# A change to a kernel

A Trainium2 kernel in raw Bass. Each change is traced through the code before it is run; then its result is given, and at the end why.

## The inputs

The reference program's inputs, by name, type and shape:

~~~text
L0_attn_x: float32 [4, 4096, 512]
L0_attn_w_in: float32 [1024, 512]
L0_attn_b_in: float32 [1024]
L0_attn_w_dt: float32 [512, 512]
L0_attn_b_dt: float32 [512]
L0_attn_A_log: float32 [512, 16]
L0_attn_w_B: float32 [16, 512]
L0_attn_b_B: float32 [16]
L0_attn_w_C: float32 [16, 512]
L0_attn_b_C: float32 [16]
L0_attn_D: float32 [512]
L0_attn_w_out: float32 [512, 512]
L0_attn_b_out: float32 [512]
L0_attn_gamma: float32 [512]
L0_attn_beta: float32 [512]
L0_ffn_Win: float32 [512, 64]
L0_ffn_bin_: float32 [64]
L0_ffn_W1: float32 [64, 16]
L0_ffn_b1: float32 [64, 16]
L0_ffn_W2: float32 [64, 16]
L0_ffn_b2: float32 [64]
L0_ffn_Wout: float32 [64, 512]
L0_ffn_bout: float32 [512]
L0_c: float32 [4, 512]
L0_wmod: float32 [512, 3072]
~~~

## The kernel

This version passes the check below. Parts that the changes do not touch are left out, as marked.

~~~python
def build_program(nc, ap, B, L, D, N, M, INNER):
    import concourse.bass as bass
    from concourse import mybir
    from contextlib import ExitStack
    f32 = mybir.dt.float32
    f32r = mybir.dt.float32r
    ALU = mybir.AluOpType
    ACT = mybir.ActivationFunctionType
    T = 128
    P = 128
    KD = D // P
    NB = L // T
    U = 64
    SU = T // U
    UNITS = KD * SU
    G = T // 32
    HN = N // 2
    J = INNER // 2
    EPS = 1e-5
    ctx = ExitStack()
    with ctx:
        def sb(name, shape, dt=f32):
            return ctx.enter_context(nc.sbuf_tensor(name, shape, dt))
        def pb(name, shape):
            return ctx.enter_context(nc.psum_tensor(name, shape, f32))
        def sem(name):
            return ctx.enter_context(nc.semaphore(name))
# ... lines 28 to 42 left out
        b_cb = sb("b_cb_col", [2 * N, 1])
        neg_a = sb("neg_a", [P, KD, N])
        w1 = sb("w1", [P, J])
        b1 = sb("b1", [P, J])
# ... lines 47 to 63 left out
        v_t = u_t = sb("v_t", [P, KD, T])
        dt_t = sb("dt_t", [P, 2, KD, T])
        u_hi = sb("u_hi", [P, D], f32r)
        u_lo = sb("u_lo", [P, D], f32r)
        u_st = sb("u_st", [P, G, D], f32r)
        cb_t = sb("cb_t", [2 * N, T])
        c_st = sb("c_st", [2 * 32, T], f32r)
        b_st = sb("b_st", [P, G, N], f32r)
        b_dg = sb("b_dg", [P, 2, G, N, 32], f32r)
        c_bc = sb("c_bc", [P, 2, N, T])
        decay = sb("decay", [P, KD, SU, N, U])
        dec0 = sb("dec0", [P, 2, SU, N])
        carry = sb("carry", [P, N])
        hs = sb("hs", [P, 4, N, U])
        state = sb("state", [P, KD, N])
        pr = sb("pr", [P, 2, N, T])
        yx = sb("yx", [P, T])
        xn2 = sb("xn2", [P, D])
        h2_t = sb("h2_t", [P, KD, T])
        rel = sb("rel", [P, J, T])
        t1 = rel[:, 0:D // T, :].rearrange("p a b -> p (a b)")
# ... lines 85 to 89 left out
        idle = sb("idle", [P, 1])
        work = decay[:, :, :, :, :].rearrange("p a b c d -> p (a b c d)")
        wm4 = work[:, 0:KD * 4 * D].rearrange("p (k n) -> p k n", k=KD)
        wmg = work[:, 0:KD * 2 * D].rearrange("p (k n) -> p k n", k=KD)
        row = lambda n: work[:, (2 * KD + n) * D:(2 * KD + n + 1) * D]
        gamma_b, beta_b, wout_b, bout_b, sign, gate_a, gate_b = (row(n) for n in range(7))
        c_rep = row(7).rearrange("p (k n) -> p k n", k=KD)
        b_out = x_res[0:1, 0, :]
        bout_g = sign[64:65]
        b_ps = pb("b_ps", [P, 2, N * U])
        dn = [pb(f"dense{n}", [P, 512]) for n in range(3)]
        pre_ps = dn[2]
        c_bank = [dn[n] for n in (0, 0, 1, 0)]
        small = pb("small", [P, T])
        y_ps = s_ps = small[:, :]
        cb_ps = small[0:2 * N, :]
        bst_ps = small[:, 0:G * N]
        Q = 16
        N_WEIGHTS = 4 + 5 * 2 + 6
        once = """w_loaded b2_loaded wm_loaded wmg_loaded rows_loaded const_zeroed const_masks sel_copied
        neg_done scal_done c_exp c_one c_rcp silu_c mods_ps mods_done c_rep_done gates_ps sign_done gate_done
        bhi_split batch_ready""".split()
        per_block = {
            "SP": dict(ust_loaded_0=2 * G * Q, ust_loaded_1=2 * G * Q),
            "Pool": dict(u_done=1, xres_done=1, prod_done=UNITS, tg_done=1, x1_done=1),
            "PE": dict(xt_ps=1, xs_ps=1, v_ps=1, u_ps=1, z_ps=1, cb_made=1, bst_made=1, cbc_ps=4,
                       b_ps_done=UNITS, y_ps_done=KD, ust_free=1, res_ps=1, pre_made=1, x2t_ps=1, s_made=1,
                       g_made=1, out_ps=1),
            "ACT": dict(lv0_done=1, lv1_done=1, lv2_done=1, rstd0_done=1, rstd1_done=1, rstd2_done=1,
                        h_done=KD, ab_done=1, ev_done=1, lnv_done=1, uhi_done=1, az_done=1, ez_done=1, lz_done=1,
                        sig_done=1, cb_done=1, cbc_done=4, dec_done=2 * KD, h2_done=KD, rel_done=J),
            "DVE": dict(st0_done=1, st1_done=1, st2_done=1, mv0_done=1, mv1_done=1, mv2_done=1, xn_done=1,
                        xs_done=1, v_done=1, dt_done=1, ulo_done=1, z_done=1, mz_done=1, sz_done=1, chi_done=1,
                        clo_done=1, brep_done=1, bhi_done=1, blo_done=2, bdg_done=1, dec0_done=KD,
                        dec_zeroed=KD, carry_done=UNITS, b_fixed=UNITS, scan_done=UNITS, state_saved=KD,
                        pair_done=KD, yx_done=KD, yz_done=KD, t1_done=1, xn2_done=1, gm_done=1, out_done=1),
        }
        S = {n: sem(n) for n in once + [n for names in per_block.values() for n in names]}
        x_loaded = [sem("x_loaded_even"), sem("x_loaded_odd")]
        stored = [sem("stored_even"), sem("stored_odd")]
        FIRST = 4
        def count_up(eng, name):
            for n, v in per_block[name].items():
                eng.sem_inc(S[n], FIRST * v)
        def x_count(k, p):
            return k * (Q // 2) + (Q - p * (Q // 2))
        def batches(eng, start, part, after_scans=None):
            with eng.Fori(0, B) as batch:
                start(batch)
                k = batch * NB + FIRST
                for m, on in ((-2, "e"), (-1, "ef"), (0, "efs"), (1, "efsb")):
                    part(k + m, m % 2, on)
                with eng.Fori(0, (NB - 4) // 2) as pair:
                    for m in (2, 3):
                        part(k + pair * 2 + m, m % 2, "efsbc")
                for m, on in ((-2, "fsbc"), (-1, "sbc"), (0, "bc"), (1, "c")):
                    part(k + (NB + m), m % 2, on)
                    if after_scans and m == -1:
                        after_scans(k + NB)
        blk = ctx.enter_context(nc.Block(no_gpsimd_drain=True))
        @blk.sync
        def _(sp):
# ... lines 152 to 155 left out
            def load(dst, src):
                sp.dma_start(dst, src).then_inc(S["w_loaded"], Q)
# ... lines 158 to 171 left out
            load(b_cb[:, :], ap["b_cb"].rearrange("(p a) -> p a", a=1))
            load(neg_a[:, :, :], ap["A_log_c"])
            sp.wait_ge(S["const_zeroed"], 7)
            sp.dma_start(b2[0:M, :], ap["b2"].rearrange("(p a) -> p a", a=1)).then_inc(S["b2_loaded"], Q)
# ... lines 176 to 181 left out
            def load_x(k, p):
                sp.dma_start(x_in[:, p, :], ap["x"][bass.ds((k - FIRST) * T, T), :]).then_inc(x_loaded[p], Q)
            def load_gates():
                for n, v in enumerate((2, 5)):
                    sp.dma_start(wmg[:, :, n * D:(n + 1) * D],
                                 ap["wmod"][:, v * D:(v + 1) * D].rearrange("(k p) n -> p k n", p=P)
                                 ).then_inc(S["wmg_loaded"], Q)
                for dst, src in ((gamma_b, "gamma"), (beta_b, "beta"), (bout_b, "bout")):
                    sp.dma_start(dst, ap[src].rearrange("(a n) -> a n", a=1).to_broadcast([P, D])
                                 ).then_inc(S["rows_loaded"], Q)
                for h in range(2):
                    sp.dma_start(wout_b[h * M:(h + 1) * M, :], ap["Wout"]).then_inc(S["rows_loaded"], Q)
            def start(batch):
                k = batch * NB + FIRST
                load_x(k, 0)
                load_x(k + 1, 1)
            def part(s, p, on):
                f, c, e = s + 1, s - 2, s + 2
                if "c" in on:
                    sp.wait_ge(S["out_done"], c + 1)
                    sp.dma_start(ap["out"][bass.ds((c - FIRST) * T, T), :], x_res[:, p, :]).then_inc(stored[p], Q)
                if "s" in on and "e" in on:
                    sp.wait_ge(S["xres_done"], s + 1)
                    load_x(e, p)
                if "f" in on:
                    sp.wait_ge(S["ust_free"], f + 1)
                    for half in range(SU):
                        for quad, (src, done) in enumerate(((u_hi, "uhi_done"), (u_hi, "uhi_done"),
                                                            (u_lo, "ulo_done"), (u_lo, "ulo_done"))):
                            if half == 0:
                                sp.wait_ge(S[done], f + 1)
                            for g in range(half * G // SU, (half + 1) * G // SU):
                                sp.dma_start(u_st[32 * quad:32 * quad + 32, g, :].bitcast(f32),
                                             src[32 * g:32 * g + 32, :].bitcast(f32)
                                             ).then_inc(S[f"ust_loaded_{half}"], Q)
            def after_scans(k):
                sp.wait_ge(S["scan_done"], k * UNITS)
                load_gates()
            load_gates()
# ... lines 221 to 226 left out
        def _(gp):
# ... lines 228 to 233 left out
            def select(view, base, pattern, n):
                gp.affine_select(out=view, in_=view, compare_op=ALU.not_equal, fill=1.0, base=base,
                                 pattern=pattern, channel_multiplier=1).then_inc(S["const_masks"], 1)
                gp.wait_ge(S["const_masks"], n)
# ... lines 238 to 243 left out
            def start(batch):
                gp.wait_ge(S["batch_ready"], batch + 1)
            def part(s, p, on):
                f, b, q = s + 1, s - 1, 1 - p
                for u in range(UNITS):
                    j, half = u // SU, u % SU
                    if u == 5 and "f" in on:
                        gp.wait_ge(S["dt_done"], f + 1)
                        gp.wait_ge(S["u_ps"], f)
                        gp.tensor_tensor(u_t[:, :, :], dt_t[:, q, :, :], xs_t[:, q, :, :], ALU.mult
                                         ).then_inc(S["u_done"], 1)
                    if u == 5 and "b" in on:
                        gp.wait_ge(S["t1_done"], b + 1)
                        gp.tensor_tensor(t1, t1, gain[:, :], ALU.mult).then_inc(S["tg_done"], 1)
                        gp.wait_ge(S["tg_done"], b + 1)
                        gp.tensor_tensor(x_res[:, q, :], x_res[:, q, :], t1, ALU.add
                                         ).then_inc(S["x1_done"], 1)
                    if "s" in on:
                        gp.wait_ge(S["scan_done"], s * UNITS + (u + 1))
                        if u == 0:
                            gp.wait_ge(S["cbc_done"], s * 4 + 4)
                        if half == 0:
                            gp.wait_ge(S["y_ps_done"], s * KD + (j - 1))
                        gp.tensor_tensor(pr[:, j % 2, :, half * U:(half + 1) * U], hs[:, u % 4, :, :],
                                         c_bc[:, p, :, half * U:(half + 1) * U], ALU.mult
                                         ).then_inc(S["prod_done"], 1)
# ... lines 270 to 276 left out
        def _(pe):
# ... lines 278 to 289 left out
            def start(batch):
                pe.wait_ge(S["c_rep_done"], batch + 1)
                pe.wait_ge(S["wmg_loaded"], batch * (2 * Q) + 2 * Q)
                pe.wait_ge(S["out_done"], batch * NB + FIRST)
                for n in range(2):
                    for j in range(KD):
                        last = mm(dn[n][:, :], c_rep[:, j, :], wmg[:, j, n * D:(n + 1) * D],
                                  start=(j == 0), stop=(j == KD - 1))
                last.then_inc(S["gates_ps"], 1)
                pe.wait_ge(S["batch_ready"], batch + 1)
            def scan_input(s, p, u):
                j, half = u // SU, u % SU
                if u == 0:
                    pe.wait_ge(S["bdg_done"], s + 1)
                if u < SU:
                    pe.wait_ge(S[f"ust_loaded_{half}"], s * (2 * G * Q) + 2 * G * Q)
                pe.wait_ge(S["scan_done"], s * UNITS + (u - 1))
                for g in range(2):
                    for h in range(2):
# ... lines 309 to 313 left out
            def sum_states(s, j):
                pe.wait_ge(S["pair_done"], s * KD + (j + 1))
                pe.wait_ge(S["yx_done"], s * KD + j)
                for n in range(HN):
                    last = mm(y_ps, ident[:, :], pr[:, j % 2, n, :], start=(n == 0),
                              stop=(n == HN - 1))
                last.then_inc(S["y_ps_done"], 1)
            def broadcast_c(f, part4):
                pe.wait_ge(S["clo_done"], f + 1)
                for n in range(4):
                    if part4 == 1 and n == 1:
                        last.then_inc(S["ust_free"], 1)
                    last = mm(c_bank[part4][:, n * T:(n + 1) * T], sel_c[:, 4 * part4 + n, :], c_st[:, :],
                              start=True, stop=True)
                last.then_inc(S["cbc_ps"], 1)
            def transpose4(dst, src, ready):
                for j in range(KD):
                    last = nc.tensor.transpose(dst[:, j * P:(j + 1) * P], src[:, j * P:(j + 1) * P], ident[:, :])
                last.then_inc(ready, 1)
            def project(dst, w, col, src, ready):
                for m in range(KD):
                    for j in range(KD):
                        last = mm(dst[:, m * T:(m + 1) * T], w[:, j, col + m * P:col + (m + 1) * P], src[:, j, :],
                                  start=(j == 0), stop=(j == KD - 1))
                last.then_inc(ready, 1)
            def part(s, p, on):
                f, b, c, q = s + 1, s - 1, s - 2, 1 - p
                small_read = lambda name, v: pe.wait_ge(S[name], v)
                for u in range(UNITS):
                    if u == 0:
                        if "s" in on:
                            scan_input(s, p, 0)
                        if "c" in on:
# ... lines 347 to 349 left out
                            for j in range(KD):
                                last = mm(s_ps, win2[:, j, :], h2_t[:, j, :], start=(j == 0), stop=(j == KD - 1))
                            last.then_inc(S["s_made"], 1)
                        if "f" in on:
# ... lines 354 to 377 left out
                    if u == 2:
# ... lines 379 to 381 left out
                        if "f" in on:
                            pe.wait_ge(S["h_done"], f * KD + KD)
                            project(dn[0], w_in, 0, h_t[:, q, :, :], S["xs_ps"])
                        if "c" in on:
# ... lines 386 to 389 left out
                    if u == 3:
                        if "f" in on:
                            small_read("yx_done", f * KD - KD)
                            pe.wait_ge(S["xs_done"], f + 1)
                            for j in range(KD):
                                last = mm(cb_ps, w_cb[:, j, :], xs_t[:, q, j, :], start=(j == 0),
                                          stop=(j == KD - 1))
                            last.then_inc(S["cb_made"], 1)
# ... lines 398 to 405 left out
                    if u == 4:
# ... lines 407 to 414 left out
                        if "f" in on:
                            if "s" in on:
                                small_read("yx_done", s * KD + 1)
                            pe.wait_ge(S["brep_done"], f + 1)
                            for g in range(G):
                                last = mm(bst_ps[:, g * N:(g + 1) * N],
# ... lines 421 to 423 left out
                    if u == 5:
# ... lines 425 to 435 left out
                        if "s" in on:
                            if "f" in on:
                                small_read("blo_done", f * 2 + 2)
                            sum_states(s, 1)
                    if u == 6:
# ... lines 441 to 458 left out
        def _(act):
            count_up(act, "ACT")
            A = nc.scalar.activation
            nc.scalar.preload_act_table_set("natural_log_exp_and_others")
            act.wait_ge(S["c_exp"], Q)
            A(c_tmp[:, :, :], c_t[:, :, :], ACT.Exp, scale=-1.0).then_inc(S["c_exp"], 1)
            act.wait_ge(S["w_loaded"], Q * N_WEIGHTS)
            A(neg_a[:, :, :], neg_a[:, :, :], ACT.Exp).then_inc(S["neg_done"], 1)
            def start(batch):
                act.wait_ge(S["scal_done"], 1)
                act.wait_ge(S["batch_ready"], batch + 1)
            def decays(k, p, j, h):
                if h == 0:
                    if j == 0:
                        act.wait_ge(S["dt_done"], k + 1)
                    act.wait_ge(S["scan_done"], k * UNITS + (SU * (j + 1) - UNITS))
                for n in range(h * HN, (h + 1) * HN):
                    last = A(decay[:, j, :, n, :], dt_t[:, p, j, :].rearrange("p (s t) -> p s t", s=SU), ACT.Exp,
                             scale=neg_a[:, j, n:n + 1])
                last.then_inc(S["dec_done"], 1)
            def inv_std(n, k):
                act.wait_ge(S[f"mv{n}_done"], k + 1)
                A(lv[n][:, :], mv[n][:, 1:2], ACT.Ln, bias=eps[:, :]).then_inc(S[f"lv{n}_done"], 1)
                act.wait_ge(S[f"lv{n}_done"], k + 1)
                A(rstd[n][:, :], lv[n][:, :], ACT.Exp, scale=-0.5).then_inc(S[f"rstd{n}_done"], 1)
            def modulate(dst, psum, done, scale, shift_):
                for j in range(KD):
                    A(dst[:, j, :], psum[:, j * T:(j + 1) * T], ACT.Identity, scale=mod[:, scale + j:scale + j + 1],
                      bias=mod[:, shift_ + j:shift_ + j + 1]).then_inc(done, 1)
            def copy_c(f, q, part4):
                act.wait_ge(S["cbc_ps"], f * 4 + (part4 + 1))
                A(c_bc[:, q, 4 * part4:4 * part4 + 4, :], c_bank[part4][:, :].rearrange("p (n t) -> p n t", n=4),
                  ACT.Copy).then_inc(S["cbc_done"], 1)
            def part(s, p, on):
                f, b, c, e, q = s + 1, s - 1, s - 2, s + 2, 1 - p
                for u in range(UNITS):
                    if u == 0 and "c" in on:
                        act.wait_ge(S["s_made"], c + 1)
                        act.wait_ge(S["g_made"], c)
                        act.wait_ge(S["x1_done"], c + 1)
                        for j in range(J):
                            A(rel[:, j, :], s_ps, ACT.Relu, scale=w1[:, j:j + 1], bias=b1[:, j:j + 1]
                              ).then_inc(S["rel_done"], 1)
                    if u == 0 and "f" in on:
                        act.wait_ge(S["xt_ps"], f + 1)
                        act.wait_ge(S["res_ps"], f - 1)
                        modulate(h_t[:, q, :, :], dn[0], S["h_done"], KD, 0)
                    if "s" in on:
                        for half_tile in {0: (3,), 1: (4,), 2: (5,), 3: (6,), 4: (7,)}.get(u, ()):
                            decays(s, p, half_tile // 2, half_tile % 2)
                    if u == 3 and "f" in on:
                        act.wait_ge(S["cb_made"], f + 1)
                        act.wait_ge(S["brep_done"], f)
                        A(cb_t[:, :], cb_ps, ACT.Identity, bias=b_cb[:, :]).then_inc(S["cb_done"], 1)
                    if u == 2 and "s" in on:
                        act.wait_ge(S["z_done"], s + 1)
                        act.wait_ge(S["dt_done"], s + 1)
                        A(ez[:, :, :], sz_t[:, p, :, :], ACT.Abs).then_inc(S["az_done"], 1)
                        act.wait_ge(S["az_done"], s + 1)
                        A(ez[:, :, :], ez[:, :, :], ACT.Exp, scale=-1.0).then_inc(S["ez_done"], 1)
                        act.wait_ge(S["ez_done"], s + 1)
                        A(ez[:, :, :], ez[:, :, :], ACT.Ln, bias=1.0).then_inc(S["lz_done"], 1)
                    if u == 3 and "s" in on:
                        act.wait_ge(S["mz_done"], s + 1)
                        A(ez[:, :, :], ez[:, :, :], ACT.Exp).then_inc(S["sig_done"], 1)
                    if u == 4 and "f" in on:
                        act.wait_ge(S["v_done"], f + 1)
                        act.wait_ge(S["sz_done"], f)
                        A(ev[:, :, :], v_t[:, :, :], ACT.Abs).then_inc(S["ab_done"], 1)
                        act.wait_ge(S["ab_done"], f + 1)
                        A(ev[:, :, :], ev[:, :, :], ACT.Exp, scale=-1.0).then_inc(S["ev_done"], 1)
                        act.wait_ge(S["ev_done"], f + 1)
                        A(ev[:, :, :], ev[:, :, :], ACT.Ln, bias=1.0).then_inc(S["lnv_done"], 1)
                    if u == 5 and "f" in on:
                        decays(f, q, 0, 0)
                    if u == 5 and "b" in on:
                        inv_std(1, b)
                    if u == 5 and "f" in on:
                        act.wait_ge(S["prod_done"], f * UNITS - UNITS)
                        copy_c(f, q, 0)
                        act.wait_ge(S["ust_loaded_1"], f * (2 * G * Q))
                        act.wait_ge(S["u_ps"], f + 1)
                        A(u_hi[:, :], dn[1][:, :], ACT.Copy).then_inc(S["uhi_done"], 1)
                    if u == 6:
                        if "f" in on:
# ... lines 544 to 546 left out
                            inv_std(2, b)
                        if "e" in on:
                            inv_std(0, e)
                        if "f" in on:
                            decays(f, q, 0, 1)
                    if u == 7 and "b" in on:
                        act.wait_ge(S["x2t_ps"], b + 1)
                        act.wait_ge(S["s_made"], b)
                        modulate(h2_t, pre_ps, S["h2_done"], 3 * KD, 2 * KD)
                    if u == 7 and "f" in on:
                        decays(f, q, 1, 0)
            batches(act, start, part)
        @blk.vector
        def _(dve):
            count_up(dve, "DVE")
            V = nc.vector
            dve.wait_ge(S["const_masks"], 8)
            V.tensor_copy(sel_c[:, :, :], work[0:64, 0:N * P].rearrange("p (n c) -> p n c", n=N)
                          ).then_inc(S["sel_copied"], 1)
            V.memset(eps[:, :], EPS)
# ... lines 567 to 570 left out
            dve.wait_ge(S["c_rcp"], 1)
            V.tensor_tensor(c_t[:, :, :], c_t[:, :, :], c_tmp[:, :, :], ALU.mult).then_inc(S["silu_c"], 1)
            dve.wait_ge(S["neg_done"], 1)
            V.tensor_scalar(neg_a[:, :, :], neg_a[:, :, :], -1.0, None, ALU.mult)
            dve.wait_ge(S["w_loaded"], Q * N_WEIGHTS)
            dve.wait_ge(S["b2_loaded"], Q)
            V.scalar_tensor_tensor(b1[:, :], w1[:, :], bin2[:, :], b1[:, :], ALU.mult, ALU.add
                                   ).then_inc(S["scal_done"], 1)
            for j in range(J):
                V.tensor_scalar(w2_dg[:, j, :], ident[:, :], w2[:, j:j + 1], None, ALU.mult)
            V.tensor_copy(bias_rows[0:1, :], b_out).then_inc(S["bhi_split"], 1)
            dve.wait_ge(S["bhi_split"], 1)
# ... lines 583 to 589 left out
            def start(batch):
# ... lines 591 to 594 left out
                V.tensor_copy(mod[:, :], mod_all[:, :, bass.ds(batch, 1)].rearrange("p m b -> p (m b)"))
                V.memset(state[:, :, :], 0.0)
                dve.wait_ge(S["rows_loaded"], batch * (5 * Q) + 5 * Q)
                dve.wait_ge(S["gates_ps"], batch + 1)
                for n, gate in enumerate((gate_a, gate_b)):
                    V.tensor_scalar(sign, dn[n][:, :], 0.0, 2.0, ALU.is_ge, ALU.mult).then_inc(S["sign_done"], 1)
                    dve.wait_ge(S["sign_done"], batch * 6 + (3 * n + 1))
                    V.tensor_scalar(sign, sign, -1.0, None, ALU.add).then_inc(S["sign_done"], 1)
                    dve.wait_ge(S["sign_done"], batch * 6 + (3 * n + 2))
                    V.tensor_tensor(gate, sign, dn[n][:, :], ALU.mult).then_inc(S["sign_done"], 1)
                    dve.wait_ge(S["sign_done"], batch * 6 + (3 * n + 3))
                    V.scalar_tensor_tensor(gate, gate, 0.25, sign, ALU.max, ALU.mult).then_inc(S["gate_done"], 1)
                    dve.wait_ge(S["gate_done"], batch * 2 + (n + 1))
                V.tensor_tensor(gain[:, :], gate_a, gamma_b, ALU.mult)
                V.tensor_tensor(shift[:, :], gate_a, beta_b, ALU.mult)
                V.tensor_tensor(wout_g[:, :], gate_b, wout_b, ALU.mult)
                V.tensor_tensor(bout_g, gate_b[64:65, :], bout_b[64:65, :], ALU.mult
                                ).then_inc(S["bhi_split"], 1)
                dve.wait_ge(S["bhi_split"], batch * 2 + 2)
                V.tensor_copy(bias_rows[64:65, :], bout_g).then_inc(S["bhi_split"], 1)
                dve.wait_ge(S["bhi_split"], batch * 2 + 3)
                V.tensor_tensor(bias_rows[96:97, :], bout_g, bias_rows[64:65, :].bitcast(f32), ALU.subtract
                                ).then_inc(S["batch_ready"], 1)
                dve.wait_ge(S["batch_ready"], batch + 1)
            def set_aside(s, j):
                dve.wait_ge(S["dec_done"], s * (2 * KD) + (2 * j + 2))
                V.tensor_copy(dec0[:, j % 2, :, :], decay[:, j, :, :, 0]).then_inc(S["dec0_done"], 1)
            def zero(s, j):
                dve.wait_ge(S["dec0_done"], s * KD + (j + 1))
                V.memset(decay[:, j, :, :, 0], 0.0).then_inc(S["dec_zeroed"], 1)
            def carry_in(s, u):
                j, half = u // SU, u % SU
                if half == 0:
                    dve.wait_ge(S["dec0_done"], s * KD + (j + 1))
                    dve.wait_ge(S["state_saved"], s * KD + (j + 1 - KD))
                    before = state[:, j, :]
                else:
                    before = hs[:, (u - 1) % 4, :, U - 1]
                    dve.wait_ge(S["scan_done"], s * UNITS + u)
                V.tensor_tensor(carry[:, :], dec0[:, j % 2, half, :], before, ALU.mult).then_inc(S["carry_done"], 1)
            def add_carry(s, u):
                dve.wait_ge(S["carry_done"], s * UNITS + (u + 1))
                dve.wait_ge(S["b_ps_done"], s * UNITS + (u + 1))
                heads = b_ps[:, u % 2, :].rearrange("p (n t) -> p n t", t=U)[:, :, 0]
                V.tensor_tensor(heads, heads, carry[:, :], ALU.add).then_inc(S["b_fixed"], 1)
            def scan(s, u):
                j, half = u // SU, u % SU
                dve.wait_ge(S["b_fixed"], s * UNITS + (u + 1))
                dve.wait_ge(S["dec_zeroed"], s * KD + (j + 1))
                dve.wait_ge(S["prod_done"], s * UNITS + (u - 3))
                V.tensor_tensor_scan(hs[:, u % 4, :, :].rearrange("p n t -> p (n t)"),
                                     decay[:, j, half, :, :].rearrange("p n t -> p (n t)"), b_ps[:, u % 2, :], 0.0,
                                     ALU.mult, ALU.add).then_inc(S["scan_done"], 1)
            def save_state(s, j):
                last = SU * j + SU - 1
                dve.wait_ge(S["scan_done"], s * UNITS + (last + 1))
                V.tensor_copy(state[:, j, :], hs[:, last % 4, :, U - 1]).then_inc(S["state_saved"], 1)
            def add_pairs(s, j):
                dve.wait_ge(S["prod_done"], s * UNITS + SU * (j + 1))
                V.tensor_tensor(pr[:, j % 2, 0:HN, :], pr[:, j % 2, 0:HN, :], pr[:, j % 2, HN:N, :], ALU.add
                                ).then_inc(S["pair_done"], 1)
            def skip_y(s, p, j):
                dve.wait_ge(S["yz_done"], s * KD + j)
                dve.wait_ge(S["y_ps_done"], s * KD + (j + 1))
                V.scalar_tensor_tensor(yx[:, :], xs_t[:, p, j, :], d_skip[:, j:j + 1], y_ps,
                                       ALU.mult, ALU.add).then_inc(S["yx_done"], 1)
            def gate_y(s, p, j):
                dve.wait_ge(S["yx_done"], s * KD + (j + 1))
                V.tensor_tensor(sz_t[:, p, j, :], sz_t[:, p, j, :], yx[:, :], ALU.mult).then_inc(S["yz_done"], 1)
            def moments(n, k, src):
                V.bn_stats(st[n][:, :], src).then_inc(S[f"st{n}_done"], 1)
                dve.wait_ge(S[f"st{n}_done"], k + 1)
                V.memset(idle[:, :], 0.0)
                V.bn_aggr(mv[n][:, :], st[n][:, :]).then_inc(S[f"mv{n}_done"], 1)
            def normalize(n, k, dst, src, done):
                dve.wait_ge(S[f"rstd{n}_done"], k + 1)
                V.tensor_scalar(dst, src, mv[n][:, 0:1], rstd[n][:, :], ALU.subtract, ALU.mult).then_inc(done, 1)
            def bias4(dst, psum, bias, done):
                V.tensor_tensor(dst, psum[:, :].rearrange("p (k t) -> p k t", k=KD),
                                bias.unsqueeze(2).to_broadcast([P, KD, T]), ALU.add).then_inc(done, 1)
            def add_bias(f, q):
                dve.wait_ge(S["v_ps"], f + 1)
                dve.wait_ge(S["u_ps"], f)
                bias4(v_t[:, :, :], dn[0], b_dt[:, :], S["v_done"])
            def split_c(f):
                dve.wait_ge(S["cb_done"], f + 1)
                dve.wait_ge(S["cbc_ps"], f * 4)
                V.tensor_copy(c_st[0:32, :], cb_t[:, :]).then_inc(S["chi_done"], 1)
                dve.wait_ge(S["bst_made"], f)
                V.tensor_copy(b_rep[:, :, :, :],
                              cb_t[:, :].rearrange("p (g o t) -> p g o t", g=G, o=1
                                                   ).to_broadcast([2 * N, G, 4, 32])
                              ).then_inc(S["brep_done"], 1)
                dve.wait_ge(S["chi_done"], f + 1)
                V.tensor_tensor(c_st[32:64, :], cb_t[:, :], c_st[0:32, :].bitcast(f32), ALU.subtract
                                ).then_inc(S["clo_done"], 1)
            def softplus(f, q):
                dve.wait_ge(S["lnv_done"], f + 1)
                V.scalar_tensor_tensor(dt_t[:, q, :, :].rearrange("p k t -> p (k t)"),
                                       v_t[:, :, :].rearrange("p k t -> p (k t)"), 0.0,
                                       ev[:, :, :].rearrange("p k t -> p (k t)"), ALU.max, ALU.add
                                       ).then_inc(S["dt_done"], 1)
            def split_b(f):
                dve.wait_ge(S["bst_made"], f + 1)
                dve.wait_ge(S["bdg_done"], f)
                src = bst_ps.rearrange("p (g n) -> p g n", g=G)
                V.tensor_copy(b_st[:, :, :], src).then_inc(S["bhi_done"], 1)
                dve.wait_ge(S["bhi_done"], f + 1)
                for quad in (1, 3):
                    rows = slice(32 * quad, 32 * quad + 32)
                    V.tensor_tensor(b_st[rows, :, :], src[rows], b_st[rows, :, :].bitcast(f32),
                                    ALU.subtract).then_inc(S["blo_done"], 1)
            def spread_b(f, q):
                dve.wait_ge(S["blo_done"], f * 2 + 2)
                for g in range(G):
                    last = V.tensor_tensor(
                        b_dg[:, q, g, :, :], mask[:, :].unsqueeze(1).to_broadcast([P, N, 32]),
                        b_st[:, g, :].bitcast(f32).unsqueeze(2).to_broadcast([P, N, 32]), ALU.mult)
                last.then_inc(S["bdg_done"], 1)
            def part(s, p, on):
                f, b, c, e, q = s + 1, s - 1, s - 2, s + 2, 1 - p
                if "s" in on:
                    dve.wait_ge(S["z_ps"], s + 1)
                    bias4(sz_t[:, p, :, :], dn[1], b_in[:, KD:2 * KD], S["z_done"])
                    set_aside(s, 0)
                    carry_in(s, 0)
                    zero(s, 0)
                    add_carry(s, 0)
                    scan(s, 0)
                if "b" in on:
                    add_pairs(b, KD - 1)
                if "s" in on:
                    carry_in(s, 1)
                    add_carry(s, 1)
                    scan(s, 1)
                if "c" in on:
                    dve.wait_ge(S["g_made"], c + 1)
                    dve.wait_ge(S["out_ps"], c)
                    V.tensor_scalar(gm[:, :], dn[1][:, 0:T], b2[:, :], None, ALU.add).then_inc(S["gm_done"], 1)
                if "s" in on:
                    set_aside(s, 1)
                if "b" in on:
                    skip_y(b, q, 3)
                if "s" in on:
                    carry_in(s, 2)
                    zero(s, 1)
                    save_state(s, 0)
                    add_carry(s, 2)
                    scan(s, 2)
                if "b" in on:
                    gate_y(b, q, 3)
                if "s" in on:
                    carry_in(s, 3)
                    add_carry(s, 3)
                    scan(s, 3)
                if "f" in on:
                    dve.wait_ge(S["xs_ps"], f + 1)
                    bias4(xs_t[:, q, :, :], dn[0], b_in[:, 0:KD], S["xs_done"])
                if "s" in on:
                    set_aside(s, 2)
                    add_pairs(s, 0)
                    zero(s, 2)
                if "c" in on:
                    dve.wait_ge(S["out_ps"], c + 1)
                    V.tensor_tensor(x_res[:, p, :], x_res[:, p, :], dn[1][:, :], ALU.add
                                    ).then_inc(S["out_done"], 1)
                if "s" in on:
                    dve.wait_ge(S["lz_done"], s + 1)
                    flat = lambda t: t.rearrange("p k t -> p (k t)")
                    V.scalar_tensor_tensor(flat(ez[:, :, :]), flat(sz_t[:, p, :, :]), 0.0, flat(ez[:, :, :]), ALU.min,
                                           ALU.subtract).then_inc(S["mz_done"], 1)
                    carry_in(s, 4)
                    save_state(s, 1)
                    add_carry(s, 4)
                    scan(s, 4)
                    add_pairs(s, 1)
                    dve.wait_ge(S["sig_done"], s + 1)
                    V.tensor_tensor(sz_t[:, p, :, :], sz_t[:, p, :, :], ez[:, :, :], ALU.mult
                                    ).then_inc(S["sz_done"], 1)
                if "f" in on:
                    dve.wait_ge(S["v_ps"], f + 1)
                    dve.wait_ge(S["u_ps"], f)
# ... lines 777 to 782 left out
                if "f" in on:
                    softplus(f, q)
                if "b" in on:
                    dve.wait_ge(S["pre_made"], b + 1)
                    moments(1, b, pre_ps[:, :])
                if "f" in on:
                    split_b(f)
                if "s" in on:
                    carry_in(s, 5)
                    set_aside(s, 3)
                    add_carry(s, 5)
                    zero(s, 3)
                if "b" in on:
                    dve.wait_ge(S["g_made"], b)
                    normalize(1, b, t1, pre_ps[:, :], S["t1_done"])
                if "s" in on:
                    scan(s, 5)
                if "f" in on:
                    dve.wait_ge(S["uhi_done"], f + 1)
                    V.tensor_tensor(u_lo[:, :], dn[1][:, :], u_hi[:, :].bitcast(f32), ALU.subtract
                                    ).then_inc(S["ulo_done"], 1)
                if "s" in on:
                    carry_in(s, 6)
                    skip_y(s, p, 1)
                    save_state(s, 2)
                    add_carry(s, 6)
                    gate_y(s, p, 1)
                    scan(s, 6)
                if "b" in on:
                    dve.wait_ge(S["x1_done"], b + 1)
                    moments(2, b, x_res[:, q, :])
                if "e" in on:
                    dve.wait_ge(x_loaded[p], x_count(e, p))
                    moments(0, e, x_in[:, p, :])
# ... lines 817 to 824 left out
                if "e" in on:
                    dve.wait_ge(S["xt_ps"], e)
                    normalize(0, e, xn[:, :], x_in[:, p, :], S["xn_done"])
                if "f" in on:
                    spread_b(f, q)
                if "s" in on:
                    skip_y(s, p, 2)
                    scan(s, 7)
                    gate_y(s, p, 2)
                    save_state(s, 3)
            batches(dve, start, part)
def kernel(L0_attn_x, L0_attn_w_in, L0_attn_b_in, L0_attn_w_dt, L0_attn_b_dt, L0_attn_A_log, L0_attn_w_B,
           L0_attn_b_B, L0_attn_w_C, L0_attn_b_C, L0_attn_D, L0_attn_w_out, L0_attn_b_out, L0_attn_gamma,
           L0_attn_beta, L0_ffn_Win, L0_ffn_bin_, L0_ffn_W1, L0_ffn_b1, L0_ffn_W2, L0_ffn_b2, L0_ffn_Wout,
           L0_ffn_bout, L0_c, L0_wmod):
    import numpy as np
    import concourse.bacc as bacc
    from concourse import mybir
    from concourse.bass_utils import run_bass_kernel_spmd
    B, L, D = L0_attn_x.shape
    N = L0_attn_A_log.shape[1]
    M, INNER = L0_ffn_W1.shape
    P = 128
    a = np.asarray
    columns = lambda v: a(v).reshape(-1, P).T
    arrays = {
        "x": a(L0_attn_x).reshape(B * L, D),
        "w_in_t": a(L0_attn_w_in).T, "w_dt_t": a(L0_attn_w_dt).T, "w_out_t": a(L0_attn_w_out).T,
        "w_cb_t": np.concatenate([a(L0_attn_w_C), a(L0_attn_w_B)]).T,
        "b_cb": np.concatenate([a(L0_attn_b_C), a(L0_attn_b_B)]),
        "b_in_c": columns(L0_attn_b_in), "b_dt_c": columns(L0_attn_b_dt), "D_c": columns(L0_attn_D),
        "A_log_c": a(L0_attn_A_log).reshape(-1, P, N).transpose(1, 0, 2),
        "b_out": L0_attn_b_out, "gamma": L0_attn_gamma, "beta": L0_attn_beta,
        "Win": L0_ffn_Win, "bin": L0_ffn_bin_, "W1": L0_ffn_W1, "b1": L0_ffn_b1, "W2": L0_ffn_W2,
        "b2": L0_ffn_b2, "Wout": L0_ffn_Wout, "bout": L0_ffn_bout,
        "c_t": a(L0_c).T.reshape(-1, P, B).transpose(1, 0, 2), "wmod": L0_wmod,
    }
    arrays = {n: np.ascontiguousarray(v) for n, v in arrays.items()}
    nc = bacc.Bacc("TRN2", target_bir_lowering=False, num_devices=1)
    ap = {n: nc.dram_tensor(f"in_{n}", v.shape, mybir.dt.from_np(v.dtype), kind="ExternalInput").ap()
          for n, v in arrays.items()}
    ap["out"] = nc.dram_tensor("out_dram", (B * L, D), mybir.dt.float32, kind="ExternalOutput").ap()
    build_program(nc, ap, B, L, D, N, M, INNER)
    r = run_bass_kernel_spmd(nc, [{f"in_{n}": v for n, v in arrays.items()}], core_ids=[0])
    return r.results[0]["out_dram"].reshape(B, L, D)
~~~

## The check

Each version is built for the chip and then run in the instruction-level simulator with its race detector on. The run must end, and the outputs must be finite and agree with the reference within bounds. A version can fail by a data race, a semaphore race, a deadlock, NaN or inf, wrong values, a read of memory that it has not written, or a refusal by the build. The simulator fills memory that was never written with NaN and refuses most reads of bytes that still belong to an earlier tile.

## Change 1, to the kernel above

~~~diff
--- before.py
+++ after.py
@@ -72,7 +72,6 @@
         b_dg = sb("b_dg", [P, 2, G, N, 32], f32r)
         c_bc = sb("c_bc", [P, 2, N, T])
         decay = sb("decay", [P, KD, SU, N, U])
-        dec0 = sb("dec0", [P, 2, SU, N])
         carry = sb("carry", [P, N])
         hs = sb("hs", [P, 4, N, U])
         state = sb("state", [P, KD, N])
@@ -100,9 +99,10 @@
         dn = [pb(f"dense{n}", [P, 512]) for n in range(3)]
         pre_ps = dn[2]
         c_bank = [dn[n] for n in (0, 0, 1, 0)]
-        small = pb("small", [P, T])
-        y_ps = s_ps = small[:, :]
-        cb_ps = small[0:2 * N, :]
+        small = pb("small", [P, 512])
+        y_ps = s_ps = small[:, 0:T]
+        head_ps = small[:, T:T + 2 * SU * N].rearrange("p (b s n) -> p b s n", b=2, s=SU)
+        cb_ps = small[0:2 * N, 0:T]
         bst_ps = small[:, 0:G * N]
         Q = 16
         N_WEIGHTS = 4 + 5 * 2 + 6
@@ -116,12 +116,12 @@
                        b_ps_done=UNITS, y_ps_done=KD, ust_free=1, res_ps=1, pre_made=1, x2t_ps=1, s_made=1,
                        g_made=1, out_ps=1),
             "ACT": dict(lv0_done=1, lv1_done=1, lv2_done=1, rstd0_done=1, rstd1_done=1, rstd2_done=1,
-                        h_done=KD, ab_done=1, ev_done=1, lnv_done=1, uhi_done=1, az_done=1, ez_done=1, lz_done=1,
+                        h_done=KD, heads_done=KD, state_saved=KD, ab_done=1, ev_done=1, lnv_done=1, uhi_done=1, az_done=1, ez_done=1, lz_done=1,
                         sig_done=1, cb_done=1, cbc_done=4, dec_done=2 * KD, h2_done=KD, rel_done=J),
             "DVE": dict(st0_done=1, st1_done=1, st2_done=1, mv0_done=1, mv1_done=1, mv2_done=1, xn_done=1,
                         xs_done=1, v_done=1, dt_done=1, ulo_done=1, z_done=1, mz_done=1, sz_done=1, chi_done=1,
-                        clo_done=1, brep_done=1, bhi_done=1, blo_done=2, bdg_done=1, dec0_done=KD,
-                        dec_zeroed=KD, carry_done=UNITS, b_fixed=UNITS, scan_done=UNITS, state_saved=KD,
+                        clo_done=1, brep_done=1, bhi_done=1, blo_done=2, bdg_done=1, carry_done=UNITS, b_fixed=UNITS,
+                        scan_done=UNITS,
                         pair_done=KD, yx_done=KD, yz_done=KD, t1_done=1, xn2_done=1, gm_done=1, out_done=1),
         }
         S = {n: sem(n) for n in once + [n for names in per_block.values() for n in names]}
@@ -473,9 +473,22 @@
                         act.wait_ge(S["dt_done"], k + 1)
                     act.wait_ge(S["scan_done"], k * UNITS + (SU * (j + 1) - UNITS))
                 for n in range(h * HN, (h + 1) * HN):
-                    last = A(decay[:, j, :, n, :], dt_t[:, p, j, :].rearrange("p (s t) -> p s t", s=SU), ACT.Exp,
+                    last = A(decay[:, j, :, n, 1:U],
+                             dt_t[:, p, j, :].rearrange("p (s t) -> p s t", s=SU)[:, :, 1:U], ACT.Exp,
                              scale=neg_a[:, j, n:n + 1])
                 last.then_inc(S["dec_done"], 1)
+            def heads(k, p, j):
+                if j == 0:
+                    act.wait_ge(S["dt_done"], k + 1)
+                act.wait_ge(S["carry_done"], k * UNITS + SU * (j - 1))
+                for half in range(SU):
+                    last = A(head_ps[:, j % 2, half, :], neg_a[:, j, :], ACT.Exp,
+                             scale=dt_t[:, p, j, half * U:half * U + 1])
+                last.then_inc(S["heads_done"], 1)
+            def save_state(k, j):
+                last = SU * j + SU - 1
+                act.wait_ge(S["scan_done"], k * UNITS + (last + 1))
+                A(state[:, j, :], hs[:, last % 4, :, U - 1], ACT.Copy).then_inc(S["state_saved"], 1)
             def inv_std(n, k):
                 act.wait_ge(S[f"mv{n}_done"], k + 1)
                 A(lv[n][:, :], mv[n][:, 1:2], ACT.Ln, bias=eps[:, :]).then_inc(S[f"lv{n}_done"], 1)
@@ -506,6 +519,10 @@
                     if "s" in on:
                         for half_tile in {0: (3,), 1: (4,), 2: (5,), 3: (6,), 4: (7,)}.get(u, ()):
                             decays(s, p, half_tile // 2, half_tile % 2)
+                        if u in (2, 4, 6):
+                            save_state(s, u // 2 - 1)
+                        if u in (0, 2, 4):
+                            heads(s, p, u // 2 + 1)
                     if u == 3 and "f" in on:
                         act.wait_ge(S["cb_made"], f + 1)
                         act.wait_ge(S["brep_done"], f)
@@ -553,7 +570,10 @@
                         act.wait_ge(S["x2t_ps"], b + 1)
                         act.wait_ge(S["s_made"], b)
                         modulate(h2_t, pre_ps, S["h2_done"], 3 * KD, 2 * KD)
+                    if u == 7 and "s" in on:
+                        save_state(s, 3)
                     if u == 7 and "f" in on:
+                        heads(f, q, 0)
                         decays(f, q, 1, 0)
             batches(act, start, part)
         @blk.vector
@@ -612,26 +632,21 @@
                                 ).then_inc(S["bhi_split"], 1)
                 dve.wait_ge(S["bhi_split"], batch * 2 + 2)
                 V.tensor_copy(bias_rows[64:65, :], bout_g).then_inc(S["bhi_split"], 1)
+                V.memset(decay[:, :, :, :, 0], 0.0)
                 dve.wait_ge(S["bhi_split"], batch * 2 + 3)
                 V.tensor_tensor(bias_rows[96:97, :], bout_g, bias_rows[64:65, :].bitcast(f32), ALU.subtract
                                 ).then_inc(S["batch_ready"], 1)
                 dve.wait_ge(S["batch_ready"], batch + 1)
-            def set_aside(s, j):
-                dve.wait_ge(S["dec_done"], s * (2 * KD) + (2 * j + 2))
-                V.tensor_copy(dec0[:, j % 2, :, :], decay[:, j, :, :, 0]).then_inc(S["dec0_done"], 1)
-            def zero(s, j):
-                dve.wait_ge(S["dec0_done"], s * KD + (j + 1))
-                V.memset(decay[:, j, :, :, 0], 0.0).then_inc(S["dec_zeroed"], 1)
             def carry_in(s, u):
                 j, half = u // SU, u % SU
                 if half == 0:
-                    dve.wait_ge(S["dec0_done"], s * KD + (j + 1))
+                    dve.wait_ge(S["heads_done"], s * KD + (j + 1))
                     dve.wait_ge(S["state_saved"], s * KD + (j + 1 - KD))
                     before = state[:, j, :]
                 else:
                     before = hs[:, (u - 1) % 4, :, U - 1]
                     dve.wait_ge(S["scan_done"], s * UNITS + u)
-                V.tensor_tensor(carry[:, :], dec0[:, j % 2, half, :], before, ALU.mult).then_inc(S["carry_done"], 1)
+                V.tensor_tensor(carry[:, :], head_ps[:, j % 2, half, :], before, ALU.mult).then_inc(S["carry_done"], 1)
             def add_carry(s, u):
                 dve.wait_ge(S["carry_done"], s * UNITS + (u + 1))
                 dve.wait_ge(S["b_ps_done"], s * UNITS + (u + 1))
@@ -640,15 +655,13 @@
             def scan(s, u):
                 j, half = u // SU, u % SU
                 dve.wait_ge(S["b_fixed"], s * UNITS + (u + 1))
-                dve.wait_ge(S["dec_zeroed"], s * KD + (j + 1))
+                dve.wait_ge(S["dec_done"], s * (2 * KD) + (2 * j + 2))
                 dve.wait_ge(S["prod_done"], s * UNITS + (u - 3))
+                if half == SU - 1:
+                    dve.wait_ge(S["state_saved"], s * KD + (j - 1))
                 V.tensor_tensor_scan(hs[:, u % 4, :, :].rearrange("p n t -> p (n t)"),
                                      decay[:, j, half, :, :].rearrange("p n t -> p (n t)"), b_ps[:, u % 2, :], 0.0,
                                      ALU.mult, ALU.add).then_inc(S["scan_done"], 1)
-            def save_state(s, j):
-                last = SU * j + SU - 1
-                dve.wait_ge(S["scan_done"], s * UNITS + (last + 1))
-                V.tensor_copy(state[:, j, :], hs[:, last % 4, :, U - 1]).then_inc(S["state_saved"], 1)
             def add_pairs(s, j):
                 dve.wait_ge(S["prod_done"], s * UNITS + SU * (j + 1))
                 V.tensor_tensor(pr[:, j % 2, 0:HN, :], pr[:, j % 2, 0:HN, :], pr[:, j % 2, HN:N, :], ALU.add
@@ -716,9 +729,7 @@
                 if "s" in on:
                     dve.wait_ge(S["z_ps"], s + 1)
                     bias4(sz_t[:, p, :, :], dn[1], b_in[:, KD:2 * KD], S["z_done"])
-                    set_aside(s, 0)
                     carry_in(s, 0)
-                    zero(s, 0)
                     add_carry(s, 0)
                     scan(s, 0)
                 if "b" in on:
@@ -731,14 +742,10 @@
                     dve.wait_ge(S["g_made"], c + 1)
                     dve.wait_ge(S["out_ps"], c)
                     V.tensor_scalar(gm[:, :], dn[1][:, 0:T], b2[:, :], None, ALU.add).then_inc(S["gm_done"], 1)
-                if "s" in on:
-                    set_aside(s, 1)
                 if "b" in on:
                     skip_y(b, q, 3)
                 if "s" in on:
                     carry_in(s, 2)
-                    zero(s, 1)
-                    save_state(s, 0)
                     add_carry(s, 2)
                     scan(s, 2)
                 if "b" in on:
@@ -751,9 +758,7 @@
                     dve.wait_ge(S["xs_ps"], f + 1)
                     bias4(xs_t[:, q, :, :], dn[0], b_in[:, 0:KD], S["xs_done"])
                 if "s" in on:
-                    set_aside(s, 2)
                     add_pairs(s, 0)
-                    zero(s, 2)
                 if "c" in on:
                     dve.wait_ge(S["out_ps"], c + 1)
                     V.tensor_tensor(x_res[:, p, :], x_res[:, p, :], dn[1][:, :], ALU.add
@@ -764,7 +769,6 @@
                     V.scalar_tensor_tensor(flat(ez[:, :, :]), flat(sz_t[:, p, :, :]), 0.0, flat(ez[:, :, :]), ALU.min,
                                            ALU.subtract).then_inc(S["mz_done"], 1)
                     carry_in(s, 4)
-                    save_state(s, 1)
                     add_carry(s, 4)
                     scan(s, 4)
                     add_pairs(s, 1)
@@ -789,9 +793,7 @@
                     split_b(f)
                 if "s" in on:
                     carry_in(s, 5)
-                    set_aside(s, 3)
                     add_carry(s, 5)
-                    zero(s, 3)
                 if "b" in on:
                     dve.wait_ge(S["g_made"], b)
                     normalize(1, b, t1, pre_ps[:, :], S["t1_done"])
@@ -804,7 +806,6 @@
                 if "s" in on:
                     carry_in(s, 6)
                     skip_y(s, p, 1)
-                    save_state(s, 2)
                     add_carry(s, 6)
                     gate_y(s, p, 1)
                     scan(s, 6)
@@ -831,7 +832,6 @@
                     skip_y(s, p, 2)
                     scan(s, 7)
                     gate_y(s, p, 2)
-                    save_state(s, 3)
             batches(dve, start, part)
 def kernel(L0_attn_x, L0_attn_w_in, L0_attn_b_in, L0_attn_w_dt, L0_attn_b_dt, L0_attn_A_log, L0_attn_w_B,
            L0_attn_b_B, L0_attn_w_C, L0_attn_b_C, L0_attn_D, L0_attn_w_out, L0_attn_b_out, L0_attn_gamma,
~~~

### Trace

1. The diff, in order.
- `dec0` leaves SBUF (2·SU·N floats a partition).
- `small` grows from `[P, T]` to `[P, 512]`. `head_ps` is new at columns 128 to 191. `y_ps`, `s_ps`, `cb_ps` are re-sliced to columns 0 to 127, and `bst_ps` is unchanged.
- Semaphores: `heads_done` is added on ACT, `state_saved` moves from DVE to ACT, and `dec0_done` and `dec_zeroed` go.
- ACT: `decays` writes `1:U` only. `heads` and `save_state` are new, called at u = 0, 2, 4, 6 and 7.
- DVE `start`: a memset of `decay[:, :, :, :, 0]` between the copy to `bias_rows[64:65]` and the subtract into `bias_rows[96:97]`.
- DVE: `set_aside`, `zero` and `save_state` go; `carry_in` reads `head_ps`; `scan` waits on `dec_done` and `state_saved`.

2. Sizes. The row uses and u = 0..7 give UNITS = 8, KD = 4, D = 512, SU = 2. `work` must hold 16 rows of 512 = 8192 floats, which equals 4·2·N·64 at N = 16. PSUM: `b_ps` is 2·1024·4 = 8 KiB, 4 banks; `dn` takes 3 and `small` 1, so 8 of 8. `head_ps` is 2·2·16 = 64 columns, 128 to 191, inside 512. Space fits, and SBUF shrinks.

3. Operands. `heads` computes Exp(scale·in) with in = `neg_a[:, j, :]` and scale = `dt_t[:, p, j, half*U:half*U+1]`, a [P, 1] pointer. The product is the same as the old column 0. The output is fp32 in PSUM from ACT, which is legal. `carry_in` has one PSUM input and one SBUF input, also legal.

4. Are the heads overwritten too early? `act.wait_ge(S["carry_done"], k * UNITS + SU * (j - 1))`. For j = 2 it is 8k+2: units 0 and 1, the readers of slot 0, are finished. For j = 0 it is 8k−2: units 4 and 5 of the block before, j = 2, slot 0. Right. `carry_in` at half 0 waits `heads_done` 4s+j+1; half 1 follows in DVE order. Both starting counts come from `count_up` (4·KD = 16 at k = 4). Closed.

5. The state move. `save_state(s, 0)` reads `hs` slot 1 after `scan_done` 8s+2. Slot 1 is rewritten by u = 5 (j = 2), which waits `state_saved` 4s+1, the save of j = 0. For u = 1 the wait is 4s−1, the save of j = 2 (slot 1) of the block before. For u = 7 it is 4s+2, the save of j = 1 (slot 3). `carry_in(s, 0)` waits 4s−3, the save of j = 0 in block s−1. Each value meets its reader.

6. Can the new waits form a cycle? At ACT u = 4, `save_state(s, 1)` needs `scan_done` 8s+4, whose scans need `decays` of j = 0 and 1, all issued by ACT u = 0. `heads(s, 2)` at u = 2 needs 8s+2 carries. `heads(s, 3)` at u = 4 needs 8s+4. At u = 7, `save_state(s, 3)` needs all eight scans; the `rstd` results that DVE takes before scan 7 were issued by ACT at u = 5 and 6, and half-tile 7 at u = 4. Block f's `heads(f, q, 0)` follows and DVE needs it only in the next part. Nothing printed closes a loop; PE's omitted lines are not judged.

7. The removed zeroing. Column 0 is now zeroed once a batch. `decays` skips it and `load_gates` rewrites it only after all scans of a batch, so within a batch zero stays. But `decay` and `work` are the same bytes, and the memset stands in `start`, where the rows of `work` are still in use. Which rows are read after it?

8. The lines in order:
`V.tensor_copy(bias_rows[64:65, :], bout_g).then_inc(S["bhi_split"], 1)`
`V.memset(decay[:, :, :, :, 0], 0.0)`
`dve.wait_ge(S["bhi_split"], batch * 2 + 3)`
`V.tensor_tensor(bias_rows[96:97, :], bout_g, bias_rows[64:65, :].bitcast(f32), ALU.subtract)`.
`bout_g = sign[64:65]`, and `sign` is `row(4)`: columns (8+4)·512 = 6144 to 6655. The memset touches every multiple of 64 in 0 to 8191 on all 128 partitions, so 6144, 6208, ..., 6592 on partition 64 as well: eight elements of `bout_g`. The subtract reads all 512.

9. Is that write ordered before the read? For batch 0 the wait is `bhi_split` ≥ 3: 1 from the setup copy, 2 from the bout product, 3 from the copy in front of the memset. The memset increments nothing and no instruction lies between it and the subtract. The wait can be met with the memset still in flight. The Trainium skill (VectorE, the DRAIN section) says a same-engine read after write on DVE with no semaphore is not safe and was measured stale. The kernel itself puts a wait after each such producer, for example `carry_done` before `add_carry`. This pair has none, in every batch from 0 on: an unordered write and read of the same SBUF bytes.

10. If the order held, the values would be wrong. At the eight columns, the low part becomes 0 − hi, so hi + lo is 0 where the gated bout should stand. If bout is nonzero, those output columns lose their bias. This would be the second symptom of the same line.

11. The shared bank. `heads` writes and `carry_in` reads bank `small`, where PE writes `y_ps`, `cb_ps`, `bst_ps` and `s_ps`. DVE issues `add_pairs(s, 0)`, raising `pair_done` to 4s+1. `sum_states(s, 0)` waits on that and on `yx_done` 4s, then writes `y_ps`. DVE goes on to `carry_in(s, 4)`, reading `head_ps` in that bank and all four quadrants, with no wait on `y_ps_done`. ACT's `heads` has no wait on any PE semaphore for `small` either: at u = 4 it waits only on carries. The exact PE slot of `sum_states(s, 0)` is in omitted lines, but `sum_states(s, 1)` at PE u = 5 is printed: it starts on `pair_done` 4s+2, raised by `add_pairs(s, 1)`, and DVE's `carry_in(s, 5)` comes after that without a wait on it. The skill's PSUM page says two engines on one bank × quadrant collide even at different columns. PE's `first_mm` clears only bits, so `head_ps` data is not lost that way. This is a second unordered access, a bank conflict.

12. Weighing. The waits on `heads_done`, `state_saved` and `carry_done` are right in number. The memset in `start` overlaps `bout_g` with no ordering to the next DVE read; it is met in batch 0 before any block and on every schedule. The bank conflict in `small` would follow in the first blocks. Wrong values at eight columns remain only if neither is reported. The forecast is a data race.

Verdict before the run: it fails with a data race (chance of passing: 3 in 100).

### Result

The version failed with a data race.

~~~text
RaceCondition: Single-core race (core 0)
WRITE(decay) without proper synchronization with prior op READ(decay) which is DVE instruction #37, but this WRITE is only synchronized with DVE instructions through #36.
Prior Instruction I-3951 : DVE TensorCopy wait:S[bhi_split]>=R[DVE_tmp_3943] out=[dt.float32r@bias_rows_set+32768:[[512, 1], [1, 512]]] in=[dt.float32@decay_set+530432:[[8192, 1], [1, 512]]]  update:S[bhi_split]++1
Current Instruction I-3952 : DVE Memset out=[dt.float32@decay_set:[[8192, 128], [64, 128]]] mode=Const constant=0 
~~~

## Trying a fix

Steps 7 to 9 found this memset's overlap with `bout_g`. I-3952 is the memset; prior read I-3951 is its copy. Offset 530432 is 64·8192+6144: partition 64, column 6144. The copy is #37; only #36 is covered. The memset must follow every row's last reader: `batch_ready` proves that.

~~~diff
--- before.py
+++ after.py
@@ -633,9 +633,9 @@
                 dve.wait_ge(S["bhi_split"], batch * 2 + 2)
                 V.tensor_copy(bias_rows[64:65, :], bout_g).then_inc(S["bhi_split"], 1)
-                V.memset(decay[:, :, :, :, 0], 0.0)
                 dve.wait_ge(S["bhi_split"], batch * 2 + 3)
                 V.tensor_tensor(bias_rows[96:97, :], bout_g, bias_rows[64:65, :].bitcast(f32), ALU.subtract
                                 ).then_inc(S["batch_ready"], 1)
                 dve.wait_ge(S["batch_ready"], batch + 1)
+                V.memset(decay[:, :, :, :, 0], 0.0)
             def carry_in(s, u):
                 j, half = u // SU, u % SU
~~~

After the subtract completes, no printed line reads the rows until the next load. The memset precedes `dt_done`, which ACT's first `decays` waits for, and `b_fixed`, which the scan waits for; `scan_done` covers the next loads. No count or size changes. The main risk is step 11's `head_ps` in the bank `small`, which this patch leaves shared with PE, and waits in left-out lines. A pass is more likely than not. Chance of passing: 66 in 100.

The patched version failed with a data race.

~~~text
PsumBankConflict: PSUM bank conflict (core 0): Activation WRITE(small) and the earlier DVE READ(small) both use PSUM bank 7, partitions 0-31, and nothing orders them: the earlier instruction is DVE instruction #63 and engine Activation is only synchronized with DVE instructions through #61. Two engines may not access one 2048-byte PSUM bank within the same 32-partition quadrant at the same time, reads included and whether or not their bytes overlap (here partitions 0-127 on DVE and 0-127 on Activation): the bank is one single-ported RAM per partition and the hardware does not arbitrate. On trn2 the NEFF runs to completion and NRT reports TRAINIUM_NC_ERROR_TYPE_PSUM_COLLISION (NRT_EXEC_COMPLETED_WITH_ERR, code 1004), a colliding read can return corrupted data and a colliding Activation or DVE write is mostly dropped; measured for every pairing of a PE write, an Activation read or write and a DVE read or write in one block, clean across quadrants and across banks. Order the two with a semaphore wait, or put them on different banks. (neuron-cc's scheduler fences such pairs, in a pass co
~~~

### A second try, on top of the first

The first fault is gone; the hidden step 11 hazard shows. ACT writes `small`; the earlier access is DVE read #63, and ACT is ordered only through #61. Counting from copy #37 makes #62 likely the first `z_done` `bias4` and #63 `carry_in(s, 0)`, reading slot 0; the writer is then `heads(s, p, 1)`, filling slot 1. Its `carry_done` wait, 8s, protects slot reuse but not the bank. The change's `head_ps` line set this off. PE's writes have the same problem beside `carry_in(s, 4)` and `heads`. A repair must keep heads off a shared bank, and PSUM has none of its 8 free. The bytes of the removed `dec0` fit in SBUF, where two slots suffice. Fencing every pair would serialize three engines.

~~~diff
--- before.py
+++ after.py
@@ -100,7 +100,7 @@
         pre_ps = dn[2]
         c_bank = [dn[n] for n in (0, 0, 1, 0)]
-        small = pb("small", [P, 512])
+        small = pb("small", [P, T])
         y_ps = s_ps = small[:, 0:T]
-        head_ps = small[:, T:T + 2 * SU * N].rearrange("p (b s n) -> p b s n", b=2, s=SU)
+        dec0 = sb("dec0", [P, 2, SU, N])
         cb_ps = small[0:2 * N, 0:T]
         bst_ps = small[:, 0:G * N]
@@ -483,5 +483,5 @@
                 act.wait_ge(S["carry_done"], k * UNITS + SU * (j - 1))
                 for half in range(SU):
-                    last = A(head_ps[:, j % 2, half, :], neg_a[:, j, :], ACT.Exp,
+                    last = A(dec0[:, j % 2, half, :], neg_a[:, j, :], ACT.Exp,
                              scale=dt_t[:, p, j, half * U:half * U + 1])
                 last.then_inc(S["heads_done"], 1)
@@ -647,5 +647,5 @@
                     before = hs[:, (u - 1) % 4, :, U - 1]
                     dve.wait_ge(S["scan_done"], s * UNITS + u)
-                V.tensor_tensor(carry[:, :], head_ps[:, j % 2, half, :], before, ALU.mult).then_inc(S["carry_done"], 1)
+                V.tensor_tensor(carry[:, :], dec0[:, j % 2, half, :], before, ALU.mult).then_inc(S["carry_done"], 1)
             def add_carry(s, u):
                 dve.wait_ge(S["carry_done"], s * UNITS + (u + 1))
~~~

ACT's heads and DVE's carries no longer touch `small`, so that bank has only its former users. In SBUF, `heads_done` orders write before read, and `carry_done` orders slot reuse. The kernel already fitted this allocation, 64 floats a partition. ACT still computes heads and saves state, and column 0 is still cleared once a batch. The remaining risk is an order that a removed DVE wait supplied, or a cycle with left-out PE lines. Chance of passing: 81 in 100.

The patched version passed the check.

The passing run confirms both cures: the memset follows the last row reader, and the heads leave the bank. It was not run on a chip, and no run tested the second patch's hunks alone. "A repair must keep heads off a shared bank" is false: the message also allows "a semaphore wait". Step 11 paired `heads` and the carries with PE, not with each other. The #62 and #63 count guessed at left-out lines. The SBUF saving is given up.

## Why change 1 failed

The race detector's rule, seen in the first message, is that a DVE write must be synchronized with an earlier DVE instruction's read of the same bytes, even though both are on one engine. Before the change, the clearing stood in `zero(s, j)`, run in the blocks, after `batch_ready` had covered the last readers of the rows.

The second rule is the bank's: two engines need an order between accesses to one bank and quadrant, even at disjoint columns. `carry_done` freed a slot for `heads`, but the other slot lies in the same bank. While `dec0` lay in SBUF, slot order was enough.

A chip would be harmed by the memset too, though probably not through the reported pair: by the VectorE page's model, an op whose output starts in another quadrant than the last output into SBUF is held until every earlier Vector op has finished, and the memset starts at partition 0 after a copy to partition 64. The harm comes from the memset standing before the subtract. With the zeros landed, the low part is 0 − hi, and the gated bout is lost in eight columns wherever it is nonzero. That is code arithmetic, not run.

The trace in hindsight. The forecast was right. Steps 8 and 9 decided it, by tracing the memset into `bout_g`. Step 9 paired it with the later subtract; the message pairs it with the copy in front, which step 9 used only to count `bhi_split` and never tested against the write.

The second run bears out step 11's bank rule and step 12's order of symptoms, but with a pair that step 11 did not form: an ACT write and a DVE read. Step 4 closed that side after checking the slots alone. Its start count of 16 is right for `heads_done` but not for `carry_done`, which starts at 4·UNITS = 32.

Step 11 gives only part of the wait where it says `sum_states(s, 1)` "starts on `pair_done` 4s+2": with "f" it also waits `blo_done` 2f+2, raised by `split_b(f)`, and `yx_done` 4s+1. `split_b(f)` still precedes `carry_in(s, 5)`, so that pair stayed open. No run reported a PE pair, and the patched version has no `head_ps` in the bank. The slot of `sum_states(s, 0)` stays unknown. The pass shows no cycle among the waits, the omitted PE lines included.

To carry over. When a memset of a buffer is moved into a setup phase where named views share its bytes, compute which views it strikes, then check that every read that needs the old bytes has completed before it, on the same engine as well. A wait placed after the memset does not save a later read that still needs them. When a buffer moves into PSUM, check order by bank and quadrant for every pair of engines, since a wait that frees one slot does not order its neighbour.
